# A change to a kernel

A Trainium2 kernel in Tile for eight cores. Each change is traced through the code before it is run; then its result is given, and at the end why.

## The inputs

From the reference program:

~~~python
kernel_name = 'mk_decoder_postln_d1_seqx_r8_4e7def'
~~~

The reference program's inputs, by name, type and shape, before any split over the cores:

~~~text
x: bfloat16 [128, 64, 128]
ctx_1024: bfloat16 [128, 64, 128]
L0_attn_Wq: bfloat16 [128, 128]
L0_attn_bq: bfloat16 [128]
L0_attn_Wk: bfloat16 [128, 128]
L0_attn_bk: bfloat16 [128]
L0_attn_Wv: bfloat16 [128, 128]
L0_attn_bv: bfloat16 [128]
L0_attn_Wg: bfloat16 [128, 128]
L0_attn_bg: bfloat16 [128]
L0_attn_Wo: bfloat16 [128, 128]
L0_attn_bo: bfloat16 [128]
L0_attn_gamma: bfloat16 [128]
L0_attn_beta: bfloat16 [128]
L0_xattn_wq_w: bfloat16 [128, 128]
L0_xattn_wq_b: bfloat16 [128]
L0_xattn_wk_w: bfloat16 [128, 128]
L0_xattn_wk_b: bfloat16 [128]
L0_xattn_wv_w: bfloat16 [128, 128]
L0_xattn_wv_b: bfloat16 [128]
L0_xattn_wo_w: bfloat16 [128, 128]
L0_xattn_wo_b: bfloat16 [128]
L0_ffn_w_qkv: bfloat16 [128, 384]
L0_ffn_w_o: bfloat16 [128, 128]
L0_ffn_g1: bfloat16 [128]
L0_ffn_b1: bfloat16 [128]
L0_ffn_wg: bfloat16 [128, 8]
L0_ffn_w1: bfloat16 [8, 128, 512]
L0_ffn_bb1: bfloat16 [8, 512]
L0_ffn_w2: bfloat16 [8, 512, 128]
L0_ffn_bb2: bfloat16 [8, 128]
L0_ffn_g2: bfloat16 [128]
L0_ffn_b2: bfloat16 [128]
~~~

## The kernel

This version passes the check below.

~~~python
import math
import ml_dtypes
import numpy as np
from concourse import mybir
BF = mybir.dt.bfloat16
F32 = mybir.dt.float32
ACTF = mybir.ActivationFunctionType
ALU = mybir.AluOpType
AX = mybir.AxisListType
NT = 1024
RS8 = 1.0 / math.sqrt(8.0)
NS = 4
W = NT // NS
NB = 16 // NS
NTI = 8 // NS
NG = 4 // NS
OFFS = [0, 5, 10, 15]
LNEXP = "natural_log_exp_and_others"
GELU = "gelu_apprx_tanh_and_others"
def input_shard_spec():
    ax = ("core_a", "core_b", "hbm")
    return {"x": (ax, None, None), "ctx_1024": (ax, None, None)}
def tables():
    p = np.arange(128)
    q = np.arange(64)
    ident = np.eye(128)
    cen = np.eye(128) - 1.0 / 128
    ones = np.full((128, 128), 1.0 / 128)
    one1 = np.ones((128, 64))
    cmask = (q[None, :] >= (p % 64)[:, None]).astype(np.float64)
    cb = np.concatenate([ident, cen, ones, one1, cmask], axis=1).astype(ml_dtypes.bfloat16)
    maskj = ((p[:, None] % 32) // 8 == np.arange(4)[None, :]).astype(np.float64)
    d = q[None, :] - (p % 64)[:, None]
    ret = np.where(d >= 0, np.power(0.99, np.maximum(d, 0)) * RS8, 0.0)
    eps = np.full((128, 1), 1e-5)
    cf = np.concatenate([maskj, ret, eps], axis=1).astype(np.float32)
    return cb, cf
def kernel(tc, ins, outs):
    nc = tc.nc
    cb_np, cf_np = tables()
    cb_d = nc.inline_tensor(cb_np, name="cb_tab")
    cf_d = nc.inline_tensor(cf_np, name="cf_tab")
    V, S, T, G, SP = nc.vector, nc.scalar, nc.tensor, nc.gpsimd, nc.sync
    with (
        tc.sbuf_pool(name="const", bufs=1) as cp,
        tc.sbuf_pool(name="act", bufs=1) as ap_,
        tc.sbuf_pool(name="work", bufs=2) as wp,
    ):
        def after(inst, earlier):
            for e in earlier:
                tc.add_manual_dep(inst, e.name, mybir.DependencyInfo(mybir.DependencyClass.NoSync, mybir.DependencyReason.DATA), reason="order")
        acts = []
        def table(name):
            i = S.preload_act_table_set(name)
            after(getattr(i, "ins", i), acts)
            acts.clear()
            return getattr(i, "ins", i)
        def actq(**kw):
            i = S.activation(**kw)
            acts.append(getattr(i, "ins", i))
            return acts[-1]
        S.preload_act_table_set("sigmoid_and_others")
        xin = ap_.tile([128, 8, 128], BF, name="xin")
        cin = ap_.tile([128, 8, 128], BF, name="cin")
        cb = cp.tile([128, cb_np.shape[1]], BF, name="cb")
        cf = cp.tile([128, cf_np.shape[1]], F32, name="cf")
        xv = ins["x"].rearrange("b s d -> (b s) d").rearrange("(t p) d -> p t d", p=128)
        cv = ins["ctx_1024"].rearrange("b s d -> (b s) d").rearrange("(t p) d -> p t d", p=128)
        def wload(eng, key, shape=None, src=None, name=None):
            a = ins[key]
            t = cp.tile(shape or list(a.shape), BF, name=name or key)
            eng.dma_start(out=t[:], in_=src if src is not None else a[:, :])
            return t
        vec1 = ["L0_attn_bv", "L0_attn_bg", "L0_attn_bk", "L0_attn_bq", "L0_attn_gamma", "L0_attn_beta", "L0_attn_bo"]
        vec2 = ["L0_xattn_wq_b", "L0_xattn_wk_b", "L0_xattn_wv_b", "L0_xattn_wo_b", "L0_ffn_g1", "L0_ffn_b1"]
        rows1 = cp.tile([32, 128], BF, name="rows1")
        rows2 = cp.tile([32, 128], BF, name="rows2")
        SP.dma_start(out=xin[:, 0:4, :], in_=xv[:, 0:4, :])
        S.dma_start(out=cb[:], in_=cb_d[:, :])
        SP.dma_start(out=xin[:, 4:8, :], in_=xv[:, 4:8, :])
        wk = wload(S, "L0_attn_Wk")
        wq = wload(SP, "L0_attn_Wq")
        S.dma_start(out=cf[:], in_=cf_d[:, :])
        wv = wload(SP, "L0_attn_Wv")
        wg = wload(S, "L0_attn_Wg")
        for i, v in enumerate(vec1):
            G.dma_start(out=rows1[i:i + 1, :], in_=ins[v].rearrange("(o d) -> o d", o=1))
        x_wk = wload(SP, "L0_xattn_wk_w")
        x_wv = wload(SP, "L0_xattn_wv_w")
        SP.dma_start(out=cin[:], in_=cv)
        wo = wload(SP, "L0_attn_Wo")
        x_wq = wload(SP, "L0_xattn_wq_w")
        x_wo = wload(SP, "L0_xattn_wo_w")
        for i, v in enumerate(vec2):
            G.dma_start(out=rows2[i:i + 1, :], in_=ins[v].rearrange("(o d) -> o d", o=1))
        f_qkv = wload(SP, "L0_ffn_w_qkv")
        f_wo = wload(SP, "L0_ffn_w_o")
        f_wg = wload(SP, "L0_ffn_wg")
        f_bb2 = wload(SP, "L0_ffn_bb2")
        f_bb1 = wload(SP, "L0_ffn_bb1")
        w1 = wload(SP, "L0_ffn_w1", [128, 8, 512], ins["L0_ffn_w1"].rearrange("e d f -> d e f"))
        w2 = wload(SP, "L0_ffn_w2", [128, 8, 4, 128], ins["L0_ffn_w2"].rearrange("e (p c) d -> p e c d", c=4))
        g2b = cp.tile([128, 128], BF, name="g2b")
        b2b = cp.tile([128, 128], BF, name="b2b")
        for t, k in ((g2b, "L0_ffn_g2"), (b2b, "L0_ffn_b2")):
            SP.dma_start(out=t[:], in_=ins[k][:].partition_broadcast(128))
        ID = cb[:, 0:128]
        CEN = cb[:, 128:256]
        ONE = cb[:, 256:384]
        ONE1 = cb[0:1, 384:448]
        MSK = cb[:, 448:512]
        MJ = [cf[:, j:j + 1] for j in range(4)]
        RET = cf[:, 4:68]
        EPS = cf[:, 68:69]
        vx1 = ap_.tile([128, 16, 8, 32], BF, name="vx1")
        vx2 = ap_.tile([128, 16, 8, 18], BF, name="vx2")
        vx3 = ap_.tile([128, 16, 8, 18], BF, name="vx3")
        V.memset(vx1[:], 0.0)
        for v in (vx2, vx3):
            V.memset(v[:], 0.0)
            for h2 in range(2):
                G.memset(v[64 * h2:64 * h2 + 64, :, :, 9 * h2 + 8:9 * h2 + 9], 1.0)
        mhalf = cp.tile([128, 8], F32, name="mhalf")
        V.memset(mhalf[:], -0.5)
        psum = tc.psum_pool(name="psA", bufs=3)
        pp = psum.__enter__()
        def mi(n=512, dt=F32):
            return pp.tile([128, n], dt, name="mi", tag="mi", bufs=3)
        def zct():
            return pp.tile([128, W], F32, name="zc", tag="zc", bufs=2)
        def sc():
            return pp.tile([128, 512], F32, name="sc", tag="sc", bufs=3)
        def big(name):
            return ap_.tile([128, NT], BF, name=name)
        xT, cT, qT, kT, k2T, oT, x1T, x2T, gT, nT, hT = [
            big(n) for n in ("xT", "cT", "qT", "kT", "k2T", "oT", "x1T", "x2T", "gT", "nT", "hT")]
        qm = ap_.tile([128, 4, NT], BF, name="qm")
        pT = ap_.tile([128, 8, NT], BF, name="pT")
        osb = ap_.tile([128, 8, 128], BF, name="osb")
        rall = ap_.tile([128, 8, 32], F32, name="rall")
        cols1 = cp.tile([128, 32], F32, name="cols1")
        cols2 = cp.tile([128, 32], F32, name="cols2")
        colsb = cp.tile([128, 2, 32], BF, name="colsb")
        bb1c = cp.tile([128, 4, 8], F32, name="bb1c")
        cbias = cp.tile([128, 2], F32, name="cbias")
        woc = cp.tile([128, 128], BF, name="woc")
        fwoc = cp.tile([128, 128], BF, name="fwoc")
        xw = {n: cp.tile([128, 128], BF, name="xw" + n) for n in "qkvo"}
        def col(v):
            if v in vec1:
                i = vec1.index(v)
                return cols1[:, i:i + 1]
            i = vec2.index(v)
            return cols2[:, i:i + 1]
        def colb(v):
            if v in vec1:
                i = vec1.index(v)
                return colsb[:, 0, i:i + 1]
            i = vec2.index(v)
            return colsb[:, 1, i:i + 1]
        def hs(st):
            return slice(st * W, st * W + W)
        def h5(hf):
            return slice(hf * 512, hf * 512 + 512)
        def transpose_in(src, dst, st, ev):
            pt = mi(1024, BF)
            for t in range(NTI):
                T.transpose(pt[:, t * 128:(t + 1) * 128], src[:, st * NTI + t, :], ID)
            ev(dst[:, hs(st)], pt[:, 0:W])
        def vcopy(o, i):
            V.tensor_copy(out=o, in_=i)
        def scopy(o, i):
            S.activation(out=o, in_=i, func=ACTF.Copy)
        def proj(lhsT, rhsT, st):
            pt = mi()
            T.matmul(pt[:, 0:W], lhsT=lhsT, rhs=rhsT[:, hs(st)], start=True, stop=True)
            return pt[:, 0:W]
        def vadd(dst, pt, st, bias):
            if bias is None:
                V.tensor_copy(out=dst[:, hs(st)], in_=pt)
            else:
                V.tensor_scalar(out=dst[:, hs(st)], in0=pt, scalar1=bias, scalar2=None, op0=ALU.add)
        def qmask(st):
            for j in range(4):
                V.tensor_scalar(out=qm[:, j, hs(st)], in0=qT[:, hs(st)], scalar1=MJ[j], scalar2=None, op0=ALU.mult)
        def vproj(srcT, wvt, st, brow=None):
            pt = mi()
            pv = pt[:, 0:W].rearrange("p (b x) -> p b x", b=NB)
            wr = wvt.rearrange("p (a h e) -> p a h e", h=2, e=8)
            if brow is not None:
                br = brow.rearrange("p (a h e) -> p a h e", h=2, e=8)
                for h2 in range(2):
                    T.matmul(pv[64 * h2:64 * h2 + 64].rearrange("p b (a e) -> p b a e", e=8), lhsT=ONE1,
                             rhs=br[:, :, h2, :].unsqueeze(1).to_broadcast([1, NB, 8, 8]),
                             start=True, stop=False, tile_position=(0, 64 * h2))
            for h2 in range(2):
                for bi in range(NB):
                    b = st * NB + bi
                    T.matmul(pv[64 * h2:64 * h2 + 64, bi, :], lhsT=srcT[:, b * 64:b * 64 + 64],
                             rhs=wr[:, :, h2, :], start=brow is None, stop=brow is None or bi == NB - 1, tile_position=(0, 64 * h2))
            return pt[:, 0:W]
        def vevac(pt, vx, st, w, engs):
            pv = pt.rearrange("p (b a e) -> p b a e", b=NB, a=8)
            for h2 in range(2):
                r = slice(64 * h2, 64 * h2 + 64)
                engs[h2](vx[r, st * NB:st * NB + NB, :, h2 * w:h2 * w + 8], pv[r])
        def scores(kT_, g4, g):
            pt = sc()
            r = slice(32 * g, 32 * g + 32)
            pv = pt[:].rearrange("p (jj b q) -> p jj b q", jj=2, b=4)
            for bi in range(4):
                b = g4 * 4 + bi
                cs = slice(b * 64, b * 64 + 64)
                for h2 in range(2):
                    T.matmul(pv[64 * h2:64 * h2 + 64, :, bi, :], lhsT=kT_[r, cs], rhs=qm[r, h2::2, cs],
                             start=True, stop=True, tile_position=(32 * g, 64 * h2))
            return pt
        def pdst(g4, g):
            return pT[:, 2 * g:2 * g + 2, g4 * 256:(g4 + 1) * 256]
        def ln_tail(zc, bias, dst, st):
            sq = wp.tile([128, W], BF, name=f"sq{st}")
            if bias is None:
                S.activation(out=sq[:], in_=zc[:], func=ACTF.Square)
            else:
                S.activation(out=sq[:], in_=zc[:], func=ACTF.Square, bias=bias)
            yield
            pv = mi()
            T.matmul(pv[:, 0:W], lhsT=ONE, rhs=sq[:], start=True, stop=True)
            lnv = wp.tile([128, W], F32, name=f"lnv{st}")
            S.activation(out=lnv[:], in_=pv[:, 0:W], func=ACTF.Ln, bias=EPS)
            yield
            rs = wp.tile([128, W], F32, name=f"rs{st}")
            S.activation(out=rs[:], in_=lnv[:], func=ACTF.Exp, scale=-0.5)
            yield
            if bias is None:
                V.tensor_tensor(out=dst[:, hs(st)], in0=zc[:], in1=rs[:], op=ALU.mult)
            else:
                V.scalar_tensor_tensor(out=dst[:, hs(st)], in0=zc[:], scalar=bias, in1=rs[:], op0=ALU.add, op1=ALU.mult)
            yield
        def prep1():
            pr = mi(1024, BF)
            T.transpose(pr[:, 0:len(vec1)], rows1[0:len(vec1), :], ID[0:len(vec1), 0:len(vec1)])
            V.tensor_copy(out=cols1[:, 0:len(vec1)], in_=pr[:, 0:len(vec1)])
            V.tensor_copy(out=colsb[:, 0, 0:len(vec1)], in_=pr[:, 0:len(vec1)])
        def prep_k():
            for nm, src in (("k", x_wk), ("v", x_wv)):
                pt = mi()
                T.matmul(pt[:, 0:128], lhsT=src[:], rhs=ID, start=True, stop=True)
                S.activation(out=xw[nm][:], in_=pt[:, 0:128], func=ACTF.Copy)
            pr = mi(1024, BF)
            T.transpose(pr[:, 0:len(vec2)], rows2[0:len(vec2), :], ID[0:len(vec2), 0:len(vec2)])
            V.tensor_copy(out=cols2[:, 0:len(vec2)], in_=pr[:, 0:len(vec2)])
            V.tensor_copy(out=colsb[:, 1, 0:len(vec2)], in_=pr[:, 0:len(vec2)])
        def center(src, dst):
            sm = cp.tile([128, 1], F32, name="sm", tag="sm", bufs=2)
            V.tensor_reduce(out=sm[:], in_=src[:], axis=AX.X, op=ALU.add)
            V.tensor_scalar(out=sm[:], in0=sm[:], scalar1=1.0 / 128, scalar2=None, op0=ALU.mult)
            V.tensor_scalar(out=dst[:], in0=src[:], scalar1=sm[:], scalar2=None, op0=ALU.subtract)
        def prep_o():
            center(wo, woc)
            pt = mi()
            T.matmul(pt[:, 0:1], lhsT=CEN, rhs=colb("L0_attn_bo"), start=True, stop=True)
            V.tensor_copy(out=cbias[:, 0:1], in_=pt[:, 0:1])
        def prep_q():
            pt = mi()
            T.matmul(pt[:, 0:128], lhsT=x_wq[:], rhs=ID, start=True, stop=True)
            S.activation(out=xw["q"][:], in_=pt[:, 0:128], func=ACTF.Copy)
            pt = mi()
            T.matmul(pt[:, 0:128], lhsT=x_wo[:], rhs=CEN, start=True, stop=True)
            S.activation(out=xw["o"][:], in_=pt[:, 0:128], func=ACTF.Copy)
            pt = mi()
            T.matmul(pt[:, 0:1], lhsT=CEN, rhs=colb("L0_xattn_wo_b"), start=True, stop=False)
            T.matmul(pt[:, 0:1], lhsT=xw["o"][:], rhs=colb("L0_xattn_wv_b"), start=False, stop=True)
            V.tensor_copy(out=cbias[:, 1:2], in_=pt[:, 0:1])
        def prep_f():
            center(f_wo, fwoc)
            pr = mi(1024, BF)
            for c in range(4):
                T.transpose(pr[:, c * 8:c * 8 + 8], f_bb1[0:8, c::4], ID[0:8, 0:8])
            V.tensor_copy(out=bb1c[:], in_=pr[:, 0:32].rearrange("p (c e) -> p c e", c=4))
        def stage_gate(st):
            pt = proj(wg[:], xT, st)
            actq(out=gT[:, hs(st)], in_=pt, func=ACTF.Sigmoid, bias=col("L0_attn_bg"))
        def ctx_kv(st):
            transpose_in(cin, cT, st, vcopy)
            pt = proj(xw["k"][:], cT, st)
            vadd(k2T, pt, st, col("L0_xattn_wk_b"))
            yield
            vevac(vproj(cT, xw["v"][:], st), vx2, st, 9, (scopy, vcopy))
            yield
        def softmax_pv(vx, st, rbase):
            for tp in range(NTI // 2):
                po = mi()
                pov = po[:, 0:288].rearrange("p (t a w) -> p t a w", t=2, a=8)
                for ti in range(2):
                    t = st * NTI + tp * 2 + ti
                    for bb in range(2):
                        b = 2 * t + bb
                        for pr_ in range(8):
                            T.matmul(pov[64 * bb:64 * bb + 64, ti, pr_, :], lhsT=pT[:, pr_, b * 64:b * 64 + 64],
                                     rhs=vx[:, b, pr_, :], start=True, stop=True, tile_position=(0, 64 * bb))
                pw = po[:, 0:288].rearrange("p (x w) -> p x w", w=9)
                t0 = st * NTI + tp * 2
                r = rall[:, rbase + t0 // 2, :]
                V.reciprocal(out=r, in_=pw[:, :, 8])
                V.tensor_tensor(out=osb[:, t0:t0 + 2, :].rearrange("p t (h e) -> p (t h) e", e=8),
                                in0=pw[:, :, 0:8], in1=r.unsqueeze(2).to_broadcast([128, 32, 8]), op=ALU.mult)
                yield
            pt = mi(1024, BF)
            for ti in range(NTI):
                T.transpose(pt[:, ti * 128:(ti + 1) * 128], osb[:, st * NTI + ti, :], ID)
            V.tensor_copy(out=oT[:, hs(st)], in_=pt[:, 0:W])
            yield
        def attn_softmax(kT_, vx, st, rbase, causal):
            for g4 in range(st * NG, st * NG + NG):
                for g in range(4):
                    pt = scores(kT_, g4, g)
                    S.activation(out=pdst(g4, g), in_=pt[:].rearrange("p (x n) -> p x n", x=2), func=ACTF.Exp, scale=RS8)
                    if causal:
                        o = pdst(g4, g).rearrange("p x (b q) -> p x b q", q=64)
                        V.tensor_tensor(out=o, in0=o, in1=MSK.unsqueeze(1).unsqueeze(1).to_broadcast([128, 2, 4, 64]), op=ALU.mult)
                    yield
            yield from softmax_pv(vx, st, rbase)
        def stream(st):
            vadd(kT, proj(wk[:], xT, st), st, col("L0_attn_bk"))
            vadd(qT, proj(wq[:], xT, st), st, col("L0_attn_bq"))
            yield
            qmask(st)
            vevac(vproj(xT, wv[:], st, rows1[0:1, :]), vx1, st, 8, (scopy, scopy))
            yield
            for g4 in range(st * NG, st * NG + NG):
                for g in range(4):
                    pt = scores(kT, g4, g)
                    o = pdst(g4, g).rearrange("p x (b q) -> p x b q", q=64)
                    mk = RET.unsqueeze(1).unsqueeze(1).to_broadcast([128, 2, 4, 64])
                    if g == 1:
                        tmp = wp.tile([128, 512], BF, name=f"sraw{st}")
                        S.activation(out=tmp[:], in_=pt[:], func=ACTF.Copy)
                        G.tensor_tensor(out=o, in0=tmp[:].rearrange("p (x b q) -> p x b q", x=2, b=4), in1=mk, op=ALU.mult)
                    else:
                        V.tensor_tensor(out=o, in0=pt[:].rearrange("p (x b q) -> p x b q", x=2, b=4), in1=mk, op=ALU.mult)
                    yield
            po = mi()
            vf = vx1[:].rearrange("p b (a r) w -> p b a (r w)", r=2)
            for bi in range(NB):
                b = st * NB + bi
                for par in range(2):
                    for a in range(4):
                        T.matmul(po[32 * a:32 * a + 32, bi * 64:bi * 64 + 64], lhsT=vf[:, b, a, 16 * par:16 * par + 32],
                                 rhs=pT[:, 2 * a + par, b * 64:b * 64 + 64], start=(par == 0), stop=(par == 1),
                                 tile_position=(0, 32 * a))
            S.activation(out=oT[:, hs(st)], in_=po[:, 0:W], func=ACTF.Copy)
            yield
            zc = zct()
            T.matmul(zc[:], lhsT=CEN, rhs=oT[:, hs(st)], start=True, stop=True)
            yield from ln_tail(zc, None, nT, st)
            V.tensor_scalar(out=nT[:, hs(st)], in0=nT[:, hs(st)], scalar1=col("L0_attn_gamma"), scalar2=col("L0_attn_beta"),
                            op0=ALU.mult, op1=ALU.add)
            V.tensor_tensor(out=nT[:, hs(st)], in0=nT[:, hs(st)], in1=gT[:, hs(st)], op=ALU.mult)
            zc = zct()
            T.matmul(zc[:], lhsT=CEN, rhs=xT[:, hs(st)], start=True, stop=False)
            T.matmul(zc[:], lhsT=woc[:], rhs=nT[:, hs(st)], start=False, stop=True)
            yield
            yield from ln_tail(zc, cbias[:, 0:1], x1T, st)
            vadd(qT, proj(xw["q"][:], x1T, st), st, col("L0_xattn_wq_b"))
            qmask(st)
            yield
            yield from attn_softmax(k2T, vx2, st, 0, False)
            zc = zct()
            T.matmul(zc[:], lhsT=CEN, rhs=x1T[:, hs(st)], start=True, stop=False)
            T.matmul(zc[:], lhsT=xw["o"][:], rhs=oT[:, hs(st)], start=False, stop=True)
            yield
            yield from ln_tail(zc, cbias[:, 1:2], x2T, st)
            vadd(kT, proj(f_qkv[:, 128:256], x2T, st), st, None)
            vadd(qT, proj(f_qkv[:, 0:128], x2T, st), st, None)
            yield
            qmask(st)
            vevac(vproj(x2T, f_qkv[:, 256:384], st), vx3, st, 9, (scopy, vcopy))
            yield
            yield from attn_softmax(kT, vx3, st, 4, True)
            zc = zct()
            T.matmul(zc[:], lhsT=CEN, rhs=x2T[:, hs(st)], start=True, stop=False)
            T.matmul(zc[:], lhsT=fwoc[:], rhs=oT[:, hs(st)], start=False, stop=True)
            yield
            yield from ln_tail(zc, None, nT, st)
            V.tensor_scalar(out=hT[:, hs(st)], in0=nT[:, hs(st)], scalar1=col("L0_ffn_g1"), scalar2=col("L0_ffn_b1"),
                            op0=ALU.mult, op1=ALU.add)
            yield
        wr_ = ap_.tile([128, 8, 8], F32, name="wr")
        wT = ap_.tile([8, 8, 128], BF, name="wT")
        def tcols(st, t):
            return slice(st * 512 + t, st * 512 + 512, 4)
        def router(st):
            pl = mi()
            plv = pl[:, 0:32].rearrange("p (t e) -> p t e", e=8)
            for t in range(4):
                T.matmul(plv[:, t, :], lhsT=hT[:, tcols(st, t)], rhs=f_wg[:], start=True, stop=True)
            lg = wp.tile([128, 4, 8], F32, name="lg")
            ex = wp.tile([128, 4, 8], F32, name="ex")
            mk = wp.tile([128, 4, 8], F32, name="mk")
            s8 = wp.tile([128, 4, 8], F32, name="s8")
            wrb = wp.tile([128, 4, 8], BF, name="wrb")
            sm = wp.tile([128, 4], F32, name="smr")
            bc = [128, 4, 8]
            V.tensor_copy(out=lg[:], in_=plv)
            for t in range(4):
                V.max(out=s8[:, t, :], in_=lg[:, t, :])
            V.tensor_tensor(out=mk[:], in0=lg[:], in1=s8[:, :, 1:2].to_broadcast(bc), op=ALU.is_ge)
            V.tensor_tensor(out=lg[:], in0=lg[:], in1=s8[:, :, 0:1].to_broadcast(bc), op=ALU.subtract)
            actq(out=ex[:], in_=lg[:], func=ACTF.Exp)
            yield
            V.tensor_tensor(out=ex[:], in0=ex[:], in1=mk[:], op=ALU.mult)
            V.tensor_reduce(out=sm[:], in_=ex[:], axis=AX.X, op=ALU.add)
            V.reciprocal(out=sm[:], in_=sm[:])
            w = wr_[:, st * 4:st * 4 + 4, :]
            V.tensor_tensor(out=w, in0=ex[:], in1=sm[:].unsqueeze(2).to_broadcast(bc), op=ALU.mult)
            V.tensor_copy(out=wrb[:], in_=w)
            pw8 = mi(1024, BF)
            for t in range(4):
                T.transpose(pw8[0:8, t * 128:(t + 1) * 128], wrb[:, t, :], ID)
            V.tensor_copy(out=wT[:, st * 4:st * 4 + 4, :], in_=pw8[0:8, 0:512].rearrange("p (t n) -> p t n", t=4))
            yield
        prep1()
        for st in range(NS):
            transpose_in(xin, xT, st, vcopy if st % 2 == 0 else scopy)
        for st in range(NS):
            stage_gate(st)
        table(LNEXP)
        def side():
            for _ in range(2 if NS == 4 else 6):
                yield
            prep_k()
            yield
            prep_o()
            yield
            yield from ctx_kv(0)
            prep_q()
            yield
            for st in range(1, NS):
                yield from ctx_kv(st)
            prep_f()
            yield
        done = set()
        def run(st):
            yield from stream(st)
            done.add(st)
            hf = st // (NS // 2)
            if all(i in done for i in range(hf * (NS // 2), (hf + 1) * (NS // 2))):
                yield from router(hf)
        gens = [(run(st), OFFS[st]) for st in range(NS)] + [(side(), 0)]
        step = 0
        live = list(gens)
        while live:
            for item in list(live):
                if step >= item[1] and next(item[0], "end") == "end":
                    live.remove(item)
            step += 1
        psum.__exit__(None, None, None)
        acc = ap_.tile([128, 8, 128], F32, name="acc")
        xb = ap_.tile([128, 8, 128], BF, name="xb")
        fin = ap_.tile([128, 8, 128], BF, name="fin")
        u = ap_.tile([128, 8, 128], F32, name="u")
        every = [ap_.tile([128, 8, 512], BF, name=f"every{i}") for i in range(2)]
        ov = outs[0].rearrange("b s d -> (b s) d").rearrange("(r h p t) d -> h p r (t d)", r=8, h=2, p=128)
        with (
            tc.psum_pool(name="psM", bufs=2, reuse_waits="tile") as pm,
            tc.psum_pool(name="psY", bufs=3, reuse_waits="tile") as py_,
            tc.psum_pool(name="psX", bufs=1, reuse_waits="tile") as px,
        ):
            tg = table(GELU)
            def base(st):
                pb = px.tile([128, 512], F32, name="pb", tag="px")
                for ti in range(4):
                    o = pb[:, ti * 128:(ti + 1) * 128]
                    T.matmul(o, lhsT=hT[:, tcols(st, ti)], rhs=ID, start=True, stop=False)
                    T.matmul(o, lhsT=wT[:, st * 4 + ti, :], rhs=f_bb2[:], start=False, stop=True)
                V.tensor_copy(out=acc[:, st * 4:st * 4 + 4, :], in_=pb[:].rearrange("p (t d) -> p t d", t=4))
            def xbase(st):
                pt = px.tile([128, 1024], BF, name="ptx", tag="px")
                for t in range(4):
                    T.transpose(pt[:, t * 128:(t + 1) * 128], x2T[:, tcols(st, t)], ID)
                V.tensor_tensor(out=xb[:, st * 4:st * 4 + 4, :], in0=pt[:, 0:512].rearrange("p (t d) -> p t d", t=4),
                                in1=b2b[:].unsqueeze(1).to_broadcast([128, 4, 128]), op=ALU.add)
            def mm1(e, c, st, h1):
                pt = pm.tile([128, 1024], F32, name="pm", tag="pm")
                halves = (0, 1) if st is None else (st,)
                for hf in halves:
                    T.matmul(pt[:, h5(hf)], lhsT=w1[:, e, c::4], rhs=hT[:, h5(hf)], start=True, stop=True)
                sl = slice(0, 1024) if st is None else h5(st)
                actq(out=h1[:, c, sl], in_=pt[:, sl], func=ACTF.Gelu_apprx_tanh, bias=bb1c[:, c, e:e + 1])
                if e == 0:
                    after(acts[-1], [tg])
            def mm2(e, t8, h1, pyt, k):
                st, t = t8 // 4, t8 % 4
                o = pyt[:, k * 128:(k + 1) * 128]
                for c in range(4):
                    T.matmul(o, lhsT=h1[:, c, tcols(st, t)], rhs=w2[:, e, c, :], start=(c == 0), stop=(c == 3))
            def comb(e, t8, pyt, k):
                V.scalar_tensor_tensor(out=acc[:, t8, :], in0=pyt[:, k * 128:(k + 1) * 128], scalar=wr_[:, t8, e:e + 1],
                                       in1=acc[:, t8, :], op0=ALU.mult, op1=ALU.add)
            def pytile():
                return py_.tile([128, 512], F32, name="py", tag="py")
            st6 = ap_.tile([128, 8, 6], F32, name="st6")
            mv = ap_.tile([128, 2, 8, 2], F32, name="mv")
            rs = ap_.tile([128, 2, 8], F32, name="rs2")
            def stats(src, i, tl):
                for t in tl:
                    V.bn_stats(out=st6[:, t, :], in_=src[:, t, :])
                for t in tl:
                    V.bn_aggr(out=mv[:, i, t, :], in_=st6[:, t, :])
            def rstd(i, tl, act):
                sl = slice(tl[0], tl[-1] + 1)
                if act:
                    after(actq(out=rs[:, i, sl], in_=mv[:, i, sl, 1], func=ACTF.Ln, bias=EPS), [tl_])
                    S.activation(out=rs[:, i, sl], in_=rs[:, i, sl], func=ACTF.Exp, scale=-0.5)
                else:
                    G.tensor_scalar(out=rs[:, i, sl], in0=mv[:, i, sl, 1], scalar1=1e-5, scalar2=None, op0=ALU.add)
                    G.tensor_tensor(out=rs[:, i, sl], in0=rs[:, i, sl], in1=mhalf[:, sl], op=ALU.pow)
            def final(tl, act):
                stats(acc, 0, tl)
                rstd(0, tl, act)
                for t in tl:
                    V.scalar_tensor_tensor(out=u[:, t, :], in0=acc[:, t, :], scalar=mv[:, 0, t, 0:1], in1=g2b[:],
                                           op0=ALU.subtract, op1=ALU.mult)
                yield
                for t in tl:
                    V.scalar_tensor_tensor(out=u[:, t, :], in0=u[:, t, :], scalar=rs[:, 0, t:t + 1], in1=xb[:, t, :],
                                           op0=ALU.mult, op1=ALU.add)
                stats(u, 1, tl)
                rstd(1, tl, act)
                yield
                for t in tl:
                    V.tensor_scalar(out=fin[:, t, :], in0=u[:, t, :], scalar1=mv[:, 1, t, 0:1], scalar2=rs[:, 1, t:t + 1],
                                    op0=ALU.subtract, op1=ALU.mult)
                yield
            def send(st):
                with tc.collective(replica_groups=[list(range(8))], shared_outs=[every[st][:]], sems=1) as cc:
                    (recv,) = cc.sems
                    cc.remote_dma_broadcast_einops(every[st][:], fin[:, st * 4:st * 4 + 4, :].rearrange("p t d -> p (t d)"),
                                                   remote_sem=recv, repeat="R p f -> S p R f")
                    cc.wait_inc(recv, 16, acquire=[every[st][:]])
                for i in range(2):
                    (SP, S)[i].dma_start(out=ov[st, :, i * 4:i * 4 + 4], in_=every[st][:, i * 4:i * 4 + 4, :])
            units = [(e, None) for e in range(6)] + [(6, 0), (7, 0), (6, 1), (7, 1)]
            prev = None
            def second(prev, c):
                if prev is None:
                    return
                e, st, h1 = prev
                if st is None:
                    if c % 2 == 0:
                        prev_py[0] = pytile()
                    for k in range(2):
                        t8 = c * 2 + k
                        kk = (c % 2) * 2 + k
                        mm2(e, t8, h1, prev_py[0], kk)
                        comb(e, t8, prev_py[0], kk)
                else:
                    if c == 0:
                        prev_py[0] = pytile()
                    mm2(e, st * 4 + c, h1, prev_py[0], c)
                    comb(e, st * 4 + c, prev_py[0], c)
            prev_py = [None]
            h1s = {}
            pend = None
            base(0)
            base(1)
            fA = None
            for ui, (e, st) in enumerate(units):
                h1 = wp.tile([128, 4, 1024], BF, name="h1", tag="h1", bufs=3)
                for c in range(4):
                    mm1(e, c, st, h1)
                    second(prev, c)
                    if fA is not None:
                        if next(fA, "done") == "done":
                            fA = None
                            send(0)
                prev = (e, st, h1)
                if ui == 1:
                    xbase(0)
                    xbase(1)
                if ui == 8:
                    fA = final([0, 1, 2, 3], False)
            tl_ = table(LNEXP)
            for c in range(4):
                second(prev, c)
                if fA is not None and next(fA, "done") == "done":
                    fA = None
                    send(0)
            for _ in final([4, 5, 6, 7], True):
                pass
            send(1)
~~~

## The check

Each version is built for the chip and then run in the instruction-level simulator with its race detector on. The run must end, and the outputs must be finite and agree with the reference within bounds. A version can fail by a data race, a semaphore race, a deadlock, NaN or inf, wrong values, a read of memory that it has not written, or a refusal by the build. The simulator fills memory that was never written with NaN and refuses most reads of bytes that still belong to an earlier tile. Tile gives a tile its slot at its first write; tiles of one tag take their slots in the order in which the code first writes them, while other ready work may be reordered; a deadlock over slots is found when the kernel is built.

## Change 1, to the kernel above

~~~diff
--- before.py
+++ after.py
@@ -9,12 +9,14 @@
 AX = mybir.AxisListType
 NT = 1024
 RS8 = 1.0 / math.sqrt(8.0)
+ET_ = mybir.EngineType
+MANUAL = {ET_.PE, ET_.Activation, ET_.DVE}
 NS = 4
 W = NT // NS
 NB = 16 // NS
 NTI = 8 // NS
 NG = 4 // NS
-OFFS = [0, 5, 10, 15]
+OFFS = [0, 1, 2, 3]
 LNEXP = "natural_log_exp_and_others"
 GELU = "gelu_apprx_tanh_and_others"
 def input_shard_spec():
@@ -450,11 +452,12 @@
         gens = [(run(st), OFFS[st]) for st in range(NS)] + [(side(), 0)]
         step = 0
         live = list(gens)
-        while live:
-            for item in list(live):
-                if step >= item[1] and next(item[0], "end") == "end":
-                    live.remove(item)
-            step += 1
+        with tc.manual_schedule(engines=MANUAL):
+            while live:
+                for item in list(live):
+                    if step >= item[1] and next(item[0], "end") == "end":
+                        live.remove(item)
+                step += 1
         psum.__exit__(None, None, None)
         acc = ap_.tile([128, 8, 128], F32, name="acc")
         xb = ap_.tile([128, 8, 128], BF, name="xb")
~~~

### Trace

1. The hunks in order.
   - Constants: `MANUAL` names PE, Activation and DVE. `OFFS` goes from `[0, 5, 10, 15]` to `[0, 1, 2, 3]`, so the four streams start one step apart. This alters how the PSUM tags `mi` (3 slots), `zc` (2) and `sc` (3) are shared in time.
   - The generator loop now runs inside `tc.manual_schedule(engines=MANUAL)`. Its body is unchanged, and no shape, index, semaphore or pool size changes.

2. New names: `mybir.EngineType` with members PE, Activation and DVE. These match the engine naming used for the chip, and nothing printed shows a clash. The body of `manual_schedule` is not printed. Its name and engine set say that the three listed engines issue in the order in which the code writes them. The rest depends on that reading.

3. Does the space still fit? The pools and tags are untouched: `mi` 3, `zc` 2 and `sc` 3 one-bank tiles make 8 banks. The Trainium skill's PSUM page gives 8 banks of 2 KiB per partition. A `zc` tile of 256 fp32 takes 1 KiB and is padded to one bank. The fit is exact and unchanged.

4. Per-step order of writing: `gens` lists streams 0, 1, 2, 3 and then `side()`. Each live item advances one yield per step, and stream k begins at step k. Local steps of one stream, with `NG = 1`:
   - 0: two `vadd`.
   - 1: `qmask`, `vproj`, `vevac`.
   - 2 to 5: four `scores` trips.
   - 6: `po` matmuls and the `oT` copy.
   - 7: first `zc` matmul, then `Square` in `ln_tail`.
   - 8: `pv` matmul and Ln.
   - 9: Exp.
   - 10: the `V.tensor_tensor` that reads `zc` last.
   - 11: gamma/beta, gate, second `zc` matmuls.

5. Steps of `side()` with `NS == 4`:
   - 0 and 1: bare yields.
   - 2: `prep_k`.
   - 3: `prep_o`.
   - 4 and 5: `ctx_kv(0)`.
   - 6: `prep_q`.
   - 7 and 8: `ctx_kv(1)`.
   - 9 and 10: `ctx_kv(2)`.
   - 11 and 12: `ctx_kv(3)`.
   - 13: `prep_f`.

6. Early trips, data order. At step 2 `prep_k` makes `xw["k"]` and `cols2`, and `ctx_kv(0)` reads them at step 4. `prep_o` writes `woc` and `cbias[:, 0:1]` at step 3, and stream 0 first reads `woc` at step 11. `prep_q` writes `xw["q"]` at step 6, long before stream 0's local step 16. `ctx_kv(3)` at steps 11 and 12 writes `k2T` and `vx2` for stream 3, whose cross-attention starts near step 20. Every write is written before its read, so these do not fail.

7. Early trips, `sc`. Can the three slots block in order? At step 5 all four streams have begun: stream 0 is in local 5, stream 1 in 4, stream 2 in 3, stream 3 in 2. Each `scores` tile is read in the same generator step by DVE or by an ACT copy. Those readers are written before the next `scores` matmul, and the path to them holds no later PE instruction. The slots recycle.

8. The `mi` tiles in this span are likewise read in the step that fills them. `pv` in `ln_tail` is read by the Ln written beside it. No slot of `mi` is held across a yield, and the suspicion ends there.

9. The `zc` tiles are different, because they are held from local step 7 to local step 10. First tiles are written by stream 0 at step 7, stream 1 at step 8, stream 2 at step 9 and stream 3 at step 10. With `bufs=2`, stream 0 and stream 1 take both slots. Does stream 2 find one at step 9?

10. Stream 0's `zc` is released after `V.tensor_tensor(out=dst[:, hs(st)], in0=zc[:], in1=rs[:], op=ALU.mult)`, written at step 10. Its feeders are ready: `pv` of stream 0 is on PE at step 8, Ln is on ACT at step 8, and Exp is on ACT at step 9. So the release depends only on what stands ahead of that instruction on DVE.

11. On DVE between stream 2's part of step 9 and stream 0's part of step 10 stand stream 3 and the side generator, both at step 9. Stream 3 is at local 6: PE matmuls into `po`, then an ACT copy, with nothing on DVE. `side()` is at `ctx_kv(2)`: `transpose_in(cin, cT, st, vcopy)` writes a `mi` tile with `T.transpose`, and `ev(dst[:, hs(st)], pt[:, 0:W])` is a DVE copy that reads it. Then `vadd(k2T, ...)` is another DVE op behind a PE projection.

12. The cycle follows.
    - PE stands at stream 2's `T.matmul(zc[:], lhsT=CEN, ...)` of step 9, waiting for a `zc` slot.
    - The slot comes from stream 0's DVE multiply of step 10; stream 1's multiply is step 11, later still.
    - That multiply stands behind the `vcopy` of `ctx_kv(2)` from step 9.
    - That copy needs transposes that stand on PE behind the blocked matmul.

    Neither queue can move.

13. Could other order break it? In the version before, the scheduler was free to place the DVE multiply or the side's transposes first, and offsets of 5 kept first `zc` tiles apart. With PE and DVE held to the written order, neither escape remains. The two `zc` slots are fixed by `bufs=2`.

14. Does a second place exist even without the side work? Second `zc` tiles are written at steps 11, 12, 13 and 14. Stream 3's tile at step 14 needs stream 1's, whose last read is DVE at step 16. Ahead of it on DVE is stream 0's `vadd(qT, proj(xw["q"][:], ...))` of step 16, whose PE projection is behind the step-14 matmul. The same kind of cycle returns.

15. Races: the change removes no dependency on data, and Tile still emits the semaphores, so no unordered access is created.

16. Weighing: the first fault met is the `zc` cycle at step 9, certain on every timing once the three engines keep written order, and repeated at step 14. No space or value fault precedes it. The forecast is that the build finds the instructions waiting on each other over the `zc` slots; what remains open is only whether `manual_schedule` really pins written order.

Verdict before the run: it deadlocks (chance of passing: 6 in 100).

### Result

The version deadlocked.

~~~text
concourse.bass_interp.DeadlockException: Deadlock detected!
Tile zc_685 (needed by I-686, InstMatmult from kernel.py::357) is waiting for a slot of tag 'zc' (without tag= or offset=, a tile's tag is its name) of pool 'psA' (bufs=2); all of that tag's slots are held by zc_551, zc_620.
If the tiles on a line above must be live at the same time, raise bufs= for their tag or give some of them another tag.
Core 0, ins I-688, InstActivation from kernel.py::225 deadlocked waiting for instruction I-686, InstMatmult from kernel.py::357 to complete in instruction I-688
Core 0, ins I-690, InstMatmult from kernel.py::351 deadlocked waiting for instruction I-686, InstMatmult from kernel.py::357 to start in instruction I-690
Core 0, ins I-691, InstMatmult from kernel.py::351 deadlocked waiting for instruction I-690, InstMatmult from kernel.py::351 to start in instruction I-691
Core 0, ins I-692, InstMatmult from kernel.py::351 deadlocked waiting for instruction I-691, InstMatmult from kernel.py::351 to start in instruction I-692
Core 0, ins I-694, InstMatmult from kernel.py::351 deadlocked waiting for instruction I-693, InstMatmult from kernels/tile
~~~

## Trying a fix

Steps 9 to 12 found it: zc_685, needed by I-686, is likely stream 2's; zc_551 and zc_620, likely streams 0 and 1, fill bufs=2. Four streams hold one zc each, so four slots are needed. The exact eight banks take them from mi and sc.

~~~diff
--- before.py
+++ after.py
@@ -128,9 +128,9 @@
         pp = psum.__enter__()
         def mi(n=512, dt=F32):
-            return pp.tile([128, n], dt, name="mi", tag="mi", bufs=3)
+            return pp.tile([128, n], dt, name="mi", tag="mi", bufs=2)
         def zct():
-            return pp.tile([128, W], F32, name="zc", tag="zc", bufs=2)
+            return pp.tile([128, W], F32, name="zc", tag="zc", bufs=4)
         def sc():
-            return pp.tile([128, 512], F32, name="sc", tag="sc", bufs=3)
+            return pp.tile([128, 512], F32, name="sc", tag="sc", bufs=2)
         def big(name):
             return ap_.tile([128, NT], BF, name=name)
~~~

A stream writes its next zc tile only after the last read of its previous one, so four slots suffice at both places, steps 9 and 14. The banks are 2 + 4 + 2 = 8. Fewer mi and sc slots are the new risk, but each such tile is read out in the generator step that fills it, so every slot wait points backward in written order. A fault hidden behind the deadlock in manual_schedule remains possible. Chance of passing: 88 in 100.

The patched version passed the check.

The run confirms that the patched version builds and passes; it was not run on a chip. It does not test the three slot counts one by one. The patch cures the fault and keeps both parts of the change: the close offsets and the written order. It gives up one `mi` slot and one `sc` slot, so fewer of these tiles can overlap in time. The try's sentence that four slots are needed says more than is shown. In written order four `zc` tiles are live from step 11, so four slots leave no wait on a release written later. A release written later is harmless, however, when nothing ahead of it needs work behind the blocked PE instruction. Four slots are enough.

## Why change 1 failed

A slot frees only after its tile's last use, here a read, and the listed engines keep written order; the name `manual_schedule` and the message support the second half, since its body is not printed. So a tile must not need a slot whose last reader is written later, behind work that needs a later instruction of the waiting engine. Before the change, offsets of 5 and a free scheduler protected these lines. The build stops while the instructions are being ordered, so no program exists and nothing reaches a chip.

The trace in hindsight. The forecast was right, and steps 9 to 12 decided it. Recounted, the local steps, side steps and PSUM banks agree with the code. Step 2's reading of `manual_schedule`, whose body is not printed, was a guess; the chain of PE matmuls waiting for each other to start supports it. The second cycle in step 14 holds by recount for the failing version, which did not run past the first. The patched version lacks it, since each stream holds at most one of the four `zc` slots.

To carry over. When a change pins engines to written order or moves interleaved streams closer together, count for each pool tag the tiles live at once. Where they outnumber the slots, check that the release waited for does not stand behind an instruction that needs work written after the blocked one on its engine.
